# A change to a kernel

A Trainium2 kernel in raw Bass. Each change is traced through the code before it is run; then its result is given, and at the end why.

## The inputs

From the reference program:

~~~python
kernel_name = 'mk_adaln_ffn_d1_seqx_r4_e95f4a'
_drawn_inputs = setup_inputs
def setup_inputs(seed: int=0):
    np.random.seed(seed)
    _w = jnp.asarray
    def _rec_inputs():
        import jax
        import jax.numpy as jnp
        _rk = jax.random.key(seed)
        x = -7.109e-05 + 0.9999 * jax.random.normal(jax.random.fold_in(_rk, 1), (64, 64, 1024), jnp.float32)
        _lenS = 64 - jax.random.randint(jax.random.fold_in(_rk, 7), (64,), 0, max(1, 64 // 4) + 1, jnp.int32)
        _lenS2 = 64 - jax.random.randint(jax.random.fold_in(_rk, 8), (64,), 0, max(1, 64 // 4) + 1, jnp.int32)
        itok_B_0_15 = jax.random.randint(jax.random.fold_in(_rk, 11), (64,), 0, 16, jnp.int32)
        return (x, itok_B_0_15)
    x, itok_B_0_15 = _rec_inputs()
    def _L0_cond_setup():
        import jax, jax.numpy as jnp
        import numpy as np
        B, C, T = (64, 64, 1024)
        S, D = (16, 64)
        key = jax.random.key(seed)
        k1, k2, k3 = jax.random.split(key, 3)
        x = jax.random.normal(k1, (B, C, T), dtype=jnp.float32)
        condition = jax.random.randint(k2, (B,), 0, S, dtype=jnp.int64)
        bound = float(np.sqrt(6.0 / C))
        weights = jax.random.uniform(k3, (S, C, D), dtype=jnp.float32, minval=-bound, maxval=bound)
        return {'x': x, 'condition': condition, 'weights': weights}
    _L0_cond_all = _L0_cond_setup()
    _L0_cond_in = {k: v for k, v in _L0_cond_all.items() if k in ('weights',)}
    del _L0_cond_all
    def _L0_ffn_setup():
        import jax, jax.numpy as jnp
        import numpy as np
        BATCH, SEQ, D = (2, 512, 1024)
        K, TOPK, RANK = (64, 16, 16)
        ALPHA = 32.0
        SCALING = ALPHA / RANK
        key = jax.random.key(seed)
        k1, k2, k3, k4 = jax.random.split(key, 4)
        x = jax.random.normal(k1, (BATCH, SEQ, D), dtype=jnp.float32)
        A = jax.random.normal(k2, (K, RANK, D), dtype=jnp.float32) * 0.02
        B = jax.random.normal(k3, (K, D, RANK), dtype=jnp.float32) * 0.02
        Wr = jax.random.normal(k4, (K, D), dtype=jnp.float32) * 0.02
        return {'x': x, 'A': A, 'B': B, 'Wr': Wr}
    _L0_ffn_all = _L0_ffn_setup()
    _L0_ffn_in = {k: v for k, v in _L0_ffn_all.items() if k in ('A', 'B', 'Wr')}
    del _L0_ffn_all
    return {'x': x, 'itok_B_0_15': itok_B_0_15, 'L0_cond_weights': _L0_cond_in['weights'], 'L0_ffn_A': _L0_ffn_in['A'], 'L0_ffn_B': _L0_ffn_in['B'], 'L0_ffn_Wr': _L0_ffn_in['Wr']}
def setup_inputs(seed=0):
    import zlib
    import numpy as np
    out = dict(_drawn_inputs(seed))
    spreads = {}
    factors = {}
    for name, (base, spread) in spreads.items():
        noise = np.random.default_rng([zlib.crc32(name.encode()), seed]).standard_normal(out[name].shape)
        drawn = base * np.exp(spread * noise) if base else spread * noise
        out[name] = jnp.asarray(drawn.astype(out[name].dtype))
    for name, factor in factors.items():
        out[name] = (out[name] * factor).astype(out[name].dtype)
    return out
~~~

## The kernel

This version passes the check below. Parts that the changes do not touch are left out, as marked.

~~~python
from collections import deque
from contextlib import ExitStack
import concourse.bass as bass
from concourse import mybir
F32 = mybir.dt.float32
F32R = mybir.dt.float32r
I32 = mybir.dt.int32
ALU = mybir.AluOpType
AXIS = mybir.AxisListType
ACT = mybir.ActivationFunctionType
NS = 4
# ... lines 12 to 17 stand in the diff
FIRST = ["P2", "P1", "P5", "P3", "P6", "P7", "P4"]
SECOND = ["Q2", "Q1", "Q6", "Q7", "Q4", "Q5", "Q3"]
USES1 = ["y21", "y11", "T1", "y22", "T2", "T3", "T4"]
# ... lines 21 to 26 stand in the diff
         4: ((4, 1), (5, 1)), 5: ((6, 1), (7, 1))}
# ... lines 28 to 33 stand in the diff
    if m == 1:
        return [("T1", c) for c in LATE[j]]
# ... lines 36 to 41 left out
        return [("T3", c) for c in (((0, 1), (2, 3), (), ()) if s == 0 else EARLY)[j]]
    if m == 5:
# ... lines 44 to 51 stand in the diff
    at, before, holder, nth = {}, {}, {}, {}
    def take(name, s, c):
        k = spare.popleft()
        at[name, s, c], before[name, s, c], holder[k] = k, holder.get(k), (name, s, c)
        nth[name, s, c] = len(nth) + 1
    def give(name, s):
        spare.extend(at[name, s, c] for c in range(4))
    for c in range(4):
        take("y21", 0, c)
    for s in range(NS):
        for m in range(7):
            for j in range(4):
                if s == 0 and m >= 5:
                    for k in (NO + 4, NO + 5):
                        if k in spare:
                            spare.remove(k)
                for name, c in splits_first(s, m, j):
                    take(name, s, c)
                if j == 3:
                    give(USES1[m], s)
# ... lines 72 to 81 stand in the diff
    last = {k: [key for key, place in at.items() if place == k and key[1] == 0][-1] for k in (NO + 4, NO + 5)}
    return at, before, nth, last
AT, BEFORE, NTH, LAST_XO = places()
def tile_done(s, m, j):
# ... lines 86 to 91 stand in the diff
    return 5 + COND0_ORDER.index((i, a))
def rows_all(s, r, a):
    return 4 if (s, r, a) == (0, 0, 1) else rows_number(s, 4 * r + 3, a)
# ... lines 95 to 101 stand in the diff
        def sb(name, shape, dt):
            return ctx.enter_context(nc.sbuf_tensor(name, shape, dt))
        def pb(name, shape):
            return ctx.enter_context(nc.psum_tensor(name, shape, F32))
        def sem(name):
            return ctx.enter_context(nc.semaphore(name))
        R = sb("R", [128, 2, 8, 512], F32)
        Cq = sb("Cq", [128, 4, 4, 512], F32)
        Op = sb("Op", [128, NO, 2, 512], F32R)
        Wt = sb("Wt", [128, NW, 2, 512], F32R)
        Q = sb("Q", [128, 8, 1024], F32)
# ... lines 113 to 115 left out
        Ox = sb("Ox", [128, 4, 2, 512], F32R)
# ... lines 117 to 134 left out
        Pb = pb("Pb", [128, 4, 512])
# ... lines 136 to 142 stand in the diff
        a_s, a_sc, a_exp, a_sg, a_wr = sem("a_s"), sem("a_sc"), sem("a_exp"), sem("a_sg"), sem("a_wr")
        v_lo = {name: sem(f"v_lo_{name}") for name in [*USES1, "y12", *USES2]}
        v_wlo = sem("v_wlo")
        v_prod = {name: sem(f"v_{name}") for name in ("P1", "P6", "P7", "P4")}
        v_t1, v_t2, v_t3, v_t4 = sem("v_t1"), sem("v_t2"), sem("v_t3"), sem("v_t4")
        v_asum = sem("v_asum")
# ... lines 149 to 154 stand in the diff
        l_x0 = [[sem(f"l_x0{i}{a}") for a in range(2)] for i in range(8)]
        l_x1 = [sem(f"l_x1{n}") for n in range(4)]
        l_an = [[sem(f"l_an{i}{t}") for t in range(2)] for i in range(8)]
        l_b = [sem(f"l_b{i}") for i in range(4)]
        l_xc = [sem(f"l_xc{i}") for i in range(2)]
        l_w = [sem(f"l_w{i}") for i in range(8)]
        l_q = [sem(f"l_q{i}") for i in range(8)]
# ... lines 162 to 167 stand in the diff
        Wa = xc[:, 0, :].rearrange("p (v d) -> p v d", d=64)
        Sw = SG[:, 0, :].rearrange("p (c k) -> p c k", k=64)
        banks = [Cb[:, 0, :], Cb[:, 1, :], S[:, :], T[:, :, :].rearrange("p a n -> p (a n)")]
        def y(k, lo, hi):
            return R[:, k // 2, 4 * (k % 2) + lo:4 * (k % 2) + hi, :]
        def s2_place(s, c):
# ... lines 174 to 185 stand in the diff
            return y(k, c, c + 1)[:, 0, :]
        def unit_source(n):
            m, j = n // 4, n % 4
            if m < 7:
                return (Q[:, j, 512:1024], Q[:, j, 0:512], Cq[:, 2, j, :], Q[:, j, 512:1024], Q[:, j, 0:512],
                        Q[:, j + 4, 0:512], Q[:, j + 4, 512:1024])[m]
            return (u[:, j, :], BR[:, 0, j, :], BR[:, 0, j, :], BR[:, 1, j, :], u[:, j, :], BR[:, 0, j, :],
                    BR[:, 2, j, :])[m - 7]
# ... lines 194 to 214 stand in the diff
        def x0_load(e, i, a):
            e.dma_start(x0[i][:, 512 * a:512 * a + 512], xf[128 * i:128 * i + 128, 512 * a:512 * a + 512]
                        ).then_inc(l_x0[i][a], 16)
        def x1_load(e, n):
            lo, b = 2 * (n % 2), n // 2
            e.dma_start(raws[lo // 2].rearrange("p (i a) n -> p i a n", a=2)[:, 0:2, 1, 256 * b:256 * b + 256],
                        xf[128 * lo:128 * lo + 256, 512 + 256 * b:768 + 256 * b].rearrange("(i p) n -> p i n", p=128)
                        ).then_inc(l_x1[n], 16)
        def an_load(e, i, a, n=1):
            e.dma_start(Q[:, i, 512 * a:512 * (a + n)], A[i, :, 512 * a:512 * (a + n)]).then_inc(l_an[i][a], 16)
        @block.sync
        def _(e):
# ... lines 227 to 241 stand in the diff
                e.dma_start(Wd[n], f(Wt[:, n % NW, :, :]).rearrange("p a b -> p (a b)")).then_inc(o_t[n % NW], 16)
            def cond_weights(s, half):
                e.load(which_regs, cnd[0:1, 16 * s + 8 * half:16 * s + 8 * half + 8])
                which = [e.snap(r, min_val=0, max_val=15) for r in which_regs]
                for b in range(8):
                    i, h = 4 * half + b // 2, b % 2
                    e.wait_ge(p_cond, rows_number(s - 1, i, 0 if s > 1 or i < 4 else 1))
# ... lines 249 to 251 left out
            def x_load(s, i):
                k, n = i % 2, 8 * s + i
                if i >= 2:
                    e.wait_ge(p_cond, rows_number(s, i - 2, 0))
                elif s > 1:
                    e.wait_ge(p_cond, rows_number(s - 1, 6 + i, 0))
                else:
                    e.wait_ge(*operand_used(*LAST_XO[NO + 4 + k]))
                e.dma_start(xc[:, k, :], xf[128 * n:128 * n + 128, :]).then_inc(l_xc[k], 16)
            def q_load(s, i):
                n = 8 * s + i
                e.dma_start(Q[:, i, :], xf[128 * n:128 * n + 128, :]).then_inc(l_q[i], 16)
            def q_store(s, i, lo, hi):
                n = 8 * s + i
                e.dma_start(of[128 * n:128 * n + 128, lo:hi], Q[:, i, lo:hi]).then_inc(o_q[i], 16)
# ... lines 267 to 269 left out
            e.dma_start(Q[0:64, 0, 512:1024], A[0, 0:64, 512:1024]).then_inc(l_an[0][1], 16)
# ... lines 271 to 289 left out
            for s in range(NS):
                more = s + 1 < NS
# ... lines 292 to 305 stand in the diff
                            q_load(0, j)
                        if s == 0 and 24 <= step < 28:
                            e.wait_ge(v_wlo, 25 + j)
                            q_load(0, 4 + j)
                        if more and step in (16, 20):
                            cond_weights(s + 1, (step - 16) // 4)
                        if more and step in (24, 26):
                            x_load(s + 1, (step - 24) // 2)
# ... lines 314 to 333 stand in the diff
            e.memset(wbd[:, :, :], 0.0).then_inc(g_zero, 1)
        @block.tensor
        def _(e):
            def cond_half(s, src, i, a):
# ... lines 338 to 342 left out
                                 wbd[:, i, :], start=True, stop=True)
# ... lines 344 to 350 stand in the diff
                if s:
                    e.wait_ge(l_t[k], w_landed(n))
                else:
                    e.wait_ge(v_wlo, n + 1)
                for c in range(4):
                    if j == 0:
                        e.wait_ge(v_lo[USES1[m]], 4 * s + c + 1)
                    for a, z in ((0, 0), (0, 1), (1, 0)):
                        t = e.matmul(Pb[:, j, :], Wt[:, k, a, 128 * c:128 * c + 128], part((USES1[m], s, c), z),
                                     start=fresh and (c, a, z) == (0, 0, 0), stop=(c, a) == (3, 1),
                                     skip_group_check=not fresh)
                    if j == 3 or c == 3:
                        t.then_inc(p_first, 1)
            def head():
                for n, (c, a, z) in enumerate(HEAD):
                    if a:
                        e.wait_ge(v_wlo, 1)
                    else:
                        e.wait_ge(a_whi, 1)
                    if z:
                        e.wait_ge(v_lo["y21"], c + 1)
                    else:
                        e.wait_ge(a_hi, c + 1)
                    t = e.matmul(Pb[:, 0, :], Wt[:, 0, a, 128 * c:128 * c + 128], part(("y21", 0, c), z),
                                 start=n == 0, stop=n == 11)
                t.then_inc(p_first, 1)
            def second(s, m, i):
# ... lines 378 to 384 stand in the diff
                        if s:
                            e.wait_ge(l_t[k], w_landed(n))
                        else:
                            e.wait_ge(v_wlo, n + 1)
                    for a, z in ((0, 0), (0, 1), (1, 0)):
                        t = e.matmul(Pb[:, i, :], part((USES2[m], s, c), a)[:, 128 * i:128 * i + 128], Wt[:, k, z, :],
                                     start=fresh and (c, a, z) == (0, 0, 0), stop=(c, a) == (3, 1),
# ... lines 392 to 397 stand in the diff
                    for z in (1, 0):
                        t = e.matmul(S[:, :], WrT[:, 4 * a + c, :], part((name, s, c), z),
# ... lines 400 to 405 left out
            for c in range(4):
# ... lines 407 to 413 left out
                t.then_inc(p_cond, 1)
            for s in range(NS):
                more = s + 1 < NS
                for m in range(7):
                    for j in range(4):
# ... lines 419 to 453 left out
                        if s == 0:
                            for i, a in COND0.get(4 * m + j, ()):
                                if i >= 4 and a == 0:
                                    e.wait_ge(v_wbd, 2 * i + 2)
# ... lines 458 to 466 stand in the diff
                            e.wait_ge(l_xc[k % 2], 16 * (4 * s + k // 2 + 1 + (k % 2 == 0)))
                            for a in (1, 0):
                                cond_half(s + 1, xc[:, k % 2, :], k, a)
        @block.scalar
        def _(e):
            def place_free(key):
                if BEFORE[key]:
                    e.wait_ge(*operand_used(*BEFORE[key]))
                elif AT[key] == NO + 4:
                    e.wait_ge(v_wbd, 16)
                elif NO <= AT[key] < NO + 4:
# ... lines 478 to 483 stand in the diff
                    e.wait_ge(o_t[n % NW], 16 * (n // NW))
                e.copy(Wt[:, n % NW, 0, :], unit_source(n)).then_inc(a_whi, 1)
            def cond_copy(s, i, a):
                v = rows_number(s, i, a)
                e.wait_ge(p_cond, v)
                if s:
                    e.wait_ge(v_lo["T4"], 4 * s)
                    if s == 1 and i >= 4:
                        e.wait_ge(v_s4, 4)
                e.copy(R[:, i // 4, 4 * a:4 * a + 4, 128 * (i % 4):128 * (i % 4) + 128],
# ... lines 494 to 513 left out
            def hi_second(name, s, c):
                place_free((name, s, c))
                if name == "y21":
                    e.wait_ge(a_rows, rows_all(s, 0, 1))
                elif name == "G11":
                    e.wait_ge(v_gate[3], 4 * s + c + 1)
                elif name == "S2":
                    e.wait_ge(v_s2, 4 * s + c + 1)
                elif name == "S3":
                    e.wait_ge(v_s3, 4 * s + c + 1)
                elif name == "G22":
# ... lines 525 to 532 stand in the diff
            x1_load(e, 3)
            e.dma_start(Q[64:128, 0, 512:1024], A[0, 64:128, 512:1024]).then_inc(l_an[0][1], 16)
            x0_load(e, 0, 0)
            e.wait_ge(g_zero, 1)
            e.copy(nm[:, :], sS[:, 0:4])
# ... lines 538 to 544 left out
            for c in range(4):
                place_free(("y21", 0, c))
                e.wait_ge(p_cond, c + 1)
# ... lines 548 to 553 left out
            for c in range(4):
                e.wait_ge(v_lo["y21"], c + 1)
                e.copy(R[:, 0, 4 + c, :], banks[c]).then_inc(a_rows, 1)
# ... lines 557 to 562 left out
            e.copy(WrT[:, :, 0:64], Sw).then_inc(a_wr, 1)
            for s in range(NS):
                more = s + 1 < NS
                for m, name in enumerate(FIRST):
                    for j in range(4):
                        if s == 0:
# ... lines 569 to 571 left out
                            elif m < 5:
                                e.wait_ge(v_asum, 4 * j + (0, 1, 4, 3, 2)[m])
                            elif m == 6:
                                e.wait_ge(l_b[3], 16)
# ... lines 576 to 581 stand in the diff
                            if h:
                                e.wait_ge(p_gturn, h)
# ... lines 584 to 586 left out
                        if (m, j) in ((1, 0), (3, 0 if s else 1)):
# ... lines 588 to 591 left out
                            e.copy(sS[:, :], S[:, :]).then_inc(a_s, 1)
                        if (m, j) in ((1, 1), (3, 1 if s else 2)):
# ... lines 594 to 597 left out
                            e.copy(sc[:, :, :], T[:, :, 64:128]).then_inc(a_sc, 1)
                        if (m, j) in ((2, 3), (4, 3) if s else (5, 0)):
# ... lines 600 to 603 left out
                            elif h == 0:
                                e.wait_ge(v_wr, 1)
                            e.copy(SG[:, h % 2, :], T[:, :, :].rearrange("p a n -> p (a n)")).then_inc(a_sg, 1)
# ... lines 607 to 613 stand in the diff
                            e.copy(Cq[:, {"P2": 1, "P1": 0, "P5": 3, "P3": 2}[name], j, :], Pb[:, j, :]
                                   ).then_inc(a_prod[name], 1)
                        if s == 0:
# ... lines 617 to 623 stand in the diff
                                e.wait_ge(l_b[0], 16)
                            elif m == 1:
                                e.wait_ge(v_bsum["T2b"], i + 1)
                            elif m == 2:
                                e.wait_ge(v_bsum["T3b"], 1 + i // 2)
                            elif m == 3:
                                e.wait_ge(v_bsum["T4b"], i + 1)
                            elif m == 4:
                                e.wait_ge(v_bsum["T1b"], i + 1)
                            elif m == 5:
                                e.wait_ge(l_b[2], 16)
                            unit_hi(32 + step)
                        for name, c in splits_second(s, m, i):
                            hi_second(name, s + (name == "y21"), c)
                        if more and step in (SPREAD if s == 0 else range(2, 24, 3)):
                            k = SPREAD.index(step) if s == 0 else step // 3
                            for a in (1, 0):
                                cond_copy(s + 1, k, a)
        @block.vector
        def _(e):
            def add(to, one, two, on, op=ALU.add):
                e.tensor_tensor(to, one, two, op).then_inc(on, 1)
# ... lines 646 to 651 stand in the diff
            def sum_t1(s):
                e.wait_ge(v_lo["y11"], 4 * s + 4)
                e.wait_ge(a_rows, rows_all(s, 1, 0))
                add(y(0, 0, 4), y(2, 0, 4), y(0, 0, 4), v_t1, ALU.subtract)
            def sum_t2(s, c):
                e.wait_ge(v_lo["T1"], 4 * s + c + 1)
                e.wait_ge(a_rows, rows_all(s, 1, 1))
                add(y(0, c, c + 1), y(3, c, c + 1), y(0, c, c + 1), v_t2, ALU.subtract)
            def sum_t3(s):
                e.wait_ge(v_lo["y12"], 4 * s + 4)
                add(y(2, 0, 4), y(3, 0, 4), y(2, 0, 4), v_t3, ALU.subtract)
            def sum_t4(s, lo, hi):
                e.wait_ge(v_t2, 4 * s + hi)
                add(y(1, lo, hi), y(1, lo, hi), y(0, lo, hi), v_t4, ALU.subtract)
            def sums_a(j):
# ... lines 667 to 673 left out
                e.wait_ge(v_wlo, 5 + j)
                add(A11, S1, A11, v_asum, ALU.subtract)
                e.wait_ge(v_asum, 4 * j + 3)
                e.wait_ge(v_wlo, 1 + j)
                add(A12, A12, A11, v_asum, ALU.subtract)
            def gated(s, q, j, h):
# ... lines 680 to 688 left out
                add(Cq[:, q, j, :], Cq[:, q, j, :], SG[:, h, :], v_gate[q], ALU.mult)
            def sum_s2(s, c):
                e.wait_ge(v_gate[0], 4 * s + c + 1)
                e.wait_ge(v_gate[3], 4 * s + c + 1)
                if s == 0:
                    e.wait_ge(v_t3, 1)
                elif s == 1:
                    e.wait_ge(v_wlo, 45 + c)
                add(s2_place(s, c), Cq[:, 0, c, :], Cq[:, 3, c, :], v_s2, ALU.subtract)
            def cond_first(half):
                e.load(first_regs, cnd[0:1, 8 * half:8 * half + 8])
                which = [e.snap(r, min_val=0, max_val=15) for r in first_regs]
# ... lines 701 to 729 left out
            def top_c(h):
# ... lines 731 to 735 left out
                e.tensor_reduce(den[:, :], Ex, AXIS.X, ALU.add).then_inc(v_top, 1)
# ... lines 737 to 745 left out
            def drain_first(s, m, j):
                name, P = FIRST[m], Pb[:, j, :]
                if name == "P1":
                    e.wait_ge(a_prod["P1"], 4 * s + j + 1)
                    e.wait_ge(a_prod["P2"], 4 * s + j + 1)
                    add(Cq[:, 1, j, :], P, Cq[:, 1, j, :], v_prod["P1"])
                elif name in v_prod:
                    q = {"P6": 2, "P7": 3, "P4": 0}[name]
                    e.wait_ge(p_first, tile_done(s, m, j))
                    e.wait_ge(a_prod[{"P6": "P3", "P7": "P5", "P4": "P1"}[name]], 4 * s + j + 1)
                    add(Cq[:, q, j, :], P, Cq[:, q, j, :], v_prod[name])
            def drain_second(s, m, i):
                name = SECOND[m]
                tile, half = INTO[name][0] + i, INTO[name][1]
                to = Q[:, tile, 512 * half:512 * half + 512]
# ... lines 761 to 768 stand in the diff
            for c in range(4):
                lo("y21", 0, c)
# ... lines 771 to 778 left out
            for s in range(NS):
                for m in range(7):
                    for j in range(4):
# ... lines 782 to 786 left out
                        if m != 4:
# ... lines 788 to 793 stand in the diff
                            else:
                                sums_a(2)
                        elif s == 0 and (m, j) == (1, 1):
                            sums_a(3)
                        elif m == 2:
                            sum_t2(s, j)
                        elif m == 3:
# ... lines 801 to 823 left out
                        elif m == 6:
                            lo("G12", s, j)
# ... lines 826 to 832 left out
                        drain_first(s, m, j)
# ... lines 834 to 840 stand in the diff
                            unit_lo(32 + step)
                            if m == 2:
                                e.wait_ge(v_wlo, 29 + c)
                                e.wait_ge(v_bsum["T2b"], c + 1)
                                add(u[:, c, :], u[:, c, :], BR[:, 0, c, :], v_bsum["T4b"], ALU.subtract)
                            if step in (3, 4, 5, 6):
                                n = step - 3
                                e.wait_ge(v_wlo, 33 + n)
                                e.wait_ge(v_bsum["T3b"], 1 + n // 2)
                                add(BR[:, 0, n, :], BR[:, 0, n, :], BR[:, 1, n, :], v_bsum["T2b"])
                            elif step in (15, 16, 17, 18):
                                n = step - 15
                                e.wait_ge(v_wlo, 37 + n)
                                e.wait_ge(v_bsum["T4b"], n + 1)
                                add(BR[:, 0, n, :], BR[:, 2, n, :], BR[:, 0, n, :], v_bsum["T1b"], ALU.subtract)
                        if m == 0:
                            gated(s, 0, c, 0)
                            lo("G11", s, c)
                            e.wait_ge(v_gate[0], 4 * s + c + 1)
                            e.wait_ge(v_gate[1], 4 * s + c + 1)
                            add(q[0], q[0], q[1], v_s1)
                            if c == 3:
# ... lines 863 to 869 stand in the diff
                                    sum_s2(s, c + 1)
                                e.wait_ge(v_lo["G11"], 4 * s + c + 1)
                                e.wait_ge(v_s2, 4 * s + c + 1)
                                add(q[3], q[1], s2_place(s, c), v_s3, ALU.subtract)
                            elif m == 3:
                                e.wait_ge(v_lo["G12"], 4 * s + c + 1)
                                e.wait_ge(v_lo["S2"], 4 * s + c + 1)
                                add(q[2], q[2], s2_place(s, c), v_s4, ALU.subtract)
                        elif s + 1 < NS:
                            lo("y21", s + 1, c)
                        drain_second(s, m, c)
def kernel(x, itok_B_0_15, L0_cond_weights, L0_ffn_A, L0_ffn_B, L0_ffn_Wr):
# ... lines 882 to 893 left out
    for name, a in given.items():
        a = np.ascontiguousarray(a)
        arrays[f"in_{name}"] = a
        args.append(nc.dram_tensor(f"in_{name}", a.shape, mybir.dt.from_np(a.dtype), kind="ExternalInput").ap())
    args.append(nc.dram_tensor("out_0", (64, 64, 1024), F32, kind="ExternalOutput").ap())
# ... lines 899 to 901 left out
~~~

## The check

Each version is built for the chip and then run in the instruction-level simulator with its race detector on. The run must end, and the outputs must be finite and agree with the reference within bounds. A version can fail by a data race, a semaphore race, a deadlock, NaN or inf, wrong values, a read of memory that it has not written, or a refusal by the build. The simulator fills memory that was never written with NaN and refuses most reads of bytes that still belong to an earlier tile.

## Change 1, to the kernel above

~~~diff
--- before.py
+++ after.py
@@ -12,6 +12,7 @@
 NW = 9
 NO = 8
 UNITS = 56
+BASE = [0, 56, 115, 174, 233]
 WARM = 11
 SPREAD = [1, 3, 4, 7, 16, 18, 20, 22]
 SENT = -3.4028234663852886e38
@@ -21,6 +22,10 @@
 USES2 = ["G12", "G11", "S2", "S3", "G22", "S1", "S4"]
 CHAIN = {"P5", "P3", "P7", "P4", "Q6", "Q7", "Q4", "Q3"}
 INTO = {"Q2": (4, 0), "Q1": (4, 0), "Q6": (4, 1), "Q7": (0, 1), "Q4": (0, 0), "Q5": (0, 1), "Q3": (4, 1)}
+FORMS = ["b11", "b21", "t2", "t1", "t3", "b22", "t4"]
+BANK2 = [2, 0, 2, 1, 2, 1, 2]
+INTO2 = [(0, 0), (0, 0), (0, 1), (1, 1), (1, 1), (0, 1), (1, 0)]
+MADE = [0, 6, 1, 4, 2, 3, 5]
 HEAD = [(0, 0, 0), (0, 0, 1), (1, 0, 0), (1, 0, 1), (2, 0, 0), (0, 1, 0), (1, 1, 0), (2, 0, 1), (3, 0, 0), (2, 1, 0),
         (3, 1, 0), (3, 0, 1)]
 COND0 = {0: ((0, 0), (1, 0)), 1: ((2, 0), (3, 0)), 2: ((4, 0), (5, 0)), 3: ((6, 0), (7, 0)),
@@ -28,6 +33,8 @@
 COND0_ORDER = [t for step in range(6) for t in COND0[step]]
 EARLY, LATE = ((0, 1), (2,), (3,), ()), ((), (0,), (1,), (2, 3))
 NONE = ((), (), (), ())
+def steps(s, m):
+    return 7 if s and m == 6 else 4
 def splits_first(s, m, j):
     if m == 0:
         return [("y11", c) for c in (((), (), (0, 1), (2, 3)) if s == 0 else EARLY)[j]]
@@ -44,8 +51,12 @@
         return [("T4", c) for c in EARLY[j]]
     return [("G12", j)]
 def splits_second(s, m, c):
-    if m < 6:
+    if m < 5 or m == 5 and s == 0:
         return [(USES2[m + 1], c)]
+    if m == 5:
+        return [("S4", k) for k in ((0,), (1, 2), (3,), (4,))[c]]
+    if s:
+        return [("S4", c + 5)] if c < 2 else [("y21", c - 2)] if c < 6 and s + 1 < NS else []
     return [("y21", c)] if s + 1 < NS else []
 def places():
     spare = deque([*range(NO), NO + 4, NO + 5])
@@ -72,10 +83,12 @@
                 if (m, j) == (3, 0 if s else 1):
                     give("y12", s)
         for m in range(7):
-            for i in range(4):
+            for i in range(steps(s, m)):
                 for name, c in splits_second(s, m, i):
                     take(name, s + (name == "y21"), c)
-                if i == 3:
+                if s and m == 6:
+                    spare.append(at["S4", s, i])
+                elif i == 3:
                     give(USES2[m], s)
         if s == 0:
             spare.extend(range(NO, NO + 4))
@@ -86,6 +99,21 @@
     return 49 * s + 7 * m + (j + 1 if j < 3 else 7)
 def chunk_done(s, m, c):
     return 49 * s + 7 * m + 4 + c
+def form_done(s, k):
+    return 7 * (s - 1) + k + 1
+def split_done(name, s, c):
+    return 4 * s + c + 1 if name != "S4" or s == 0 else 7 * s - 3 + c + 1
+def out_done(s, m, i, r=0):
+    if s == 0:
+        return 4 * m + i + 1
+    base = 28 + 35 * (s - 1)
+    return base + (28 + i if m == 6 else 20 + 2 * i + r if m == 5 else 4 * m + i) + 1
+def unit_use(n):
+    s = max(s for s in range(NS) if BASE[s] <= n)
+    return s, n - BASE[s]
+def unit_kept(n):
+    s, i = unit_use(n)
+    return i + 4 if s and i >= 52 else i
 def rows_number(s, i, a):
     if s:
         return 16 * s + 2 * i + 2 - a
@@ -95,7 +123,7 @@
 def f(t):
     return t.bitcast(F32)
 def adaln_ffn(nc, x, cond, wts, A, B, Wr, ident, out):
-    Wd = nc.dram_tensor("Wd", (UNITS, 128, 1024), F32, kind="Internal").ap()
+    Wd = nc.dram_tensor("Wd", (UNITS + 7, 128, 1024), F32, kind="Internal").ap()
     xf = x.rearrange("b c t -> (b c) t")
     of = out.rearrange("b c t -> (b c) t")
     with ExitStack() as ctx:
@@ -136,7 +164,7 @@
         Cb = pb("Cb", [128, 2, 512])
         S = pb("S", [128, 512])
         T = pb("T", [128, 4, 128])
-        p_first, p_second, p_cond = sem("p_first"), sem("p_second"), sem("p_cond")
+        p_first, p_second, p_cond, p_two = sem("p_first"), sem("p_second"), sem("p_cond"), sem("p_two")
         p_score, p_sturn, p_gturn = sem("p_score"), sem("p_sturn"), sem("p_gturn")
         a_hi, a_whi, a_rows = sem("a_hi"), sem("a_whi"), sem("a_rows")
         a_prod = {name: sem(f"a_{name}") for name in ("P2", "P1", "P5", "P3")}
@@ -149,6 +177,8 @@
         v_bsum = {name: sem(f"v_{name}") for name in ("T1b", "T2b", "T3b", "T4b")}
         v_gate = [sem(f"v_gate{q}") for q in range(4)]
         v_s1, v_s2, v_s3, v_s4 = sem("v_s1"), sem("v_s2"), sem("v_s3"), sem("v_s4")
+        v_two, v_twow, v_twolo = sem("v_two"), sem("v_twow"), sem("v_twolo")
+        a_twohi = sem("a_twohi")
         v_out, v_top, v_wbd, v_wr = sem("v_out"), sem("v_top"), sem("v_wbd"), sem("v_wr")
         g_zero = sem("g_zero")
         l_cn, l_id, l_wr = sem("l_cn"), sem("l_id"), sem("l_wr")
@@ -162,6 +192,8 @@
         o_q = [sem(f"o_q{i}") for i in range(8)]
         l_t = [sem(f"l_t{i}") for i in range(NW)]
         o_t = [sem(f"o_t{i}") for i in range(NW)]
+        o_two = [sem("o_two0"), sem("o_two1")]
+        o_form = [sem("o_form0"), sem("o_form1")]
         block = ctx.enter_context(nc.Block())
         raws = [BR[:, 0], BR[:, 1], BR[:, 2], u]
         x0 = [raws[i // 2][:, 2 * (i % 2):2 * (i % 2) + 2, :].rearrange("p a b -> p (a b)") for i in range(8)]
@@ -174,12 +206,29 @@
             return u[:, c, :] if s else R[:, 1, 4 + c, :]
         def part(key, a):
             k = AT[key]
+            if key[0] == "S4" and key[1]:
+                return (Op[:, k, a, :] if k < NO else Ox[:, k - NO, a, :]).rearrange("p (c n) -> p c n", n=256)
             return Op[:, k, a, :] if k < NO else Ox[:, k - NO, a, :] if k < NO + 4 else Xo[:, k - NO - 4, a, :]
+        def quarter(block, name):
+            c, n = {"b11": (0, 0), "b12": (0, 1), "b21": (1, 0), "b22": (1, 1), "t1": (0, 1), "t2": (0, 0),
+                    "t3": (1, 1), "t4": (1, 0)}[name]
+            return block[:, 2 * c:2 * c + 2, 256 * n:256 * n + 256]
+        def weight2(k):
+            c, n = [(0, 0), (1, 0), (1, 1), (0, 0), (0, 1), (1, 0), (1, 1)][k]
+            return raws[2][:, 2 * c:2 * c + 2, 256 * n:256 * n + 256]
+        def made(k, a):
+            at = 2 * (MADE.index(k) % 2) + a
+            return u[:, at, :].rearrange("p (c n) -> p c n", n=256)
+        def out2(r):
+            t, n = INTO2[r]
+            return Q[:, 4 + 2 * n:6 + 2 * n, 512 + 256 * t:768 + 256 * t]
         def source(name, s, c):
             if s == 0 and name == "y21":
                 return banks[c]
             if name == "S2":
                 return s2_place(s, c)
+            if name == "S4" and s:
+                return quarter(Cq[:, 2 if FORMS[c][0] == "b" else 3, :, :], FORMS[c])
             if name in ("G12", "G22", "G11", "S1", "S3", "S4"):
                 return Cq[:, {"G12": 2, "G22": 1, "G11": 3, "S1": 0, "S3": 3, "S4": 2}[name], c, :]
             k = {"y11": 0, "T1": 0, "T2": 0, "y21": 1, "T4": 1, "y12": 2, "T3": 2, "y22": 3}[name]
@@ -194,21 +243,28 @@
         def w_landed(n):
             return 16 * len([i for i in range(UNITS, n + 1) if i % NW == n % NW])
         def w_used(n):
-            s, m, j = n // UNITS, n % UNITS // 4, n % 4
+            s, i = unit_use(n)
+            if s and i >= 52:
+                return p_two, form_done(s, i - 52)
+            m, j = i // 4, i % 4
             return (p_first, tile_done(s, m, j)) if m < 7 else (p_second, chunk_done(s, m - 7, j))
         def operand_used(name, s, c):
             if name == "y12":
                 return p_score, 7 * s + 4 + c
             if name in USES1:
                 return p_first, chunk_done(s, USES1.index(name), c)
+            if name == "S4" and s:
+                return p_two, form_done(s, c)
             return p_second, chunk_done(s, USES2.index(name), c)
         def bank_read(s, m, j, second):
             if second and m or not second and not m:
                 s, m, second = (s, m - 1, True) if second else (s - 1, 6, True)
             else:
                 m, second = (6, False) if second else (m - 1, False)
+            if second and m == 6 and s:
+                return v_out, (out_done(s, 6, 1), out_done(s, 6, 5), out_done(s, 6, 6), out_done(s, 5, 3, 1))[j]
             if second:
-                return v_out, 28 * s + 4 * m + j + 1
+                return v_out, out_done(s, m, j, 1)
             return (v_prod if FIRST[m] in v_prod else a_prod)[FIRST[m]], 4 * s + j + 1
         def an_landed(i, a):
             return (l_an[i][0], 16) if i >= 4 else (l_an[i][a], 32 if (i, a) == (0, 1) else 16)
@@ -227,15 +283,18 @@
             which_regs = [e.alloc_register(f"w{b}") for b in range(8)]
             loaded = [UNITS]
             def weights_load(used):
-                while loaded[0] < NS * UNITS and loaded[0] - NW < used:
+                while loaded[0] < BASE[NS] and loaded[0] - NW < used:
                     n = loaded[0]
                     k, had = n % NW, n - NW
                     e.wait_ge(*w_used(had))
                     if had < UNITS:
                         e.wait_ge(o_t[k], 16 * (had // NW + 1))
-                    if n < 2 * UNITS:
-                        e.wait_ge(o_t[n % UNITS % NW], 16 * (n % UNITS // NW + 1))
-                    e.dma_start(f(Wt[:, k, :, :]).rearrange("p a b -> p (a b)"), Wd[n % UNITS]).then_inc(l_t[k], 16)
+                    i = unit_kept(n)
+                    if n < BASE[2] and i < UNITS:
+                        e.wait_ge(o_t[i % NW], 16 * (i // NW + 1))
+                    elif n < BASE[2]:
+                        e.wait_ge(o_form[MADE.index(i - UNITS) % 2], 16 * (MADE.index(i - UNITS) // 2 + 1))
+                    e.dma_start(f(Wt[:, k, :, :]).rearrange("p a b -> p (a b)"), Wd[i]).then_inc(l_t[k], 16)
                     loaded[0] += 1
             def unit_store(n):
                 e.wait_ge(v_wlo, n + 1)
@@ -292,14 +351,25 @@
                 for m in range(7):
                     for j in range(4):
                         step = 4 * m + j
-                        weights_load(UNITS * s + step)
+                        weights_load(BASE[s] + step)
+                        if s == 1 and 2 <= step < 9:
+                            k = MADE[step - 2]
+                            e.wait_ge(v_twolo, step - 1)
+                            e.dma_start(Wd[UNITS + k], u[:, 2 * (step % 2):2 * (step % 2) + 2, :].rearrange(
+                                "p a b -> p (a b)")).then_inc(o_form[step % 2], 16)
                         if s == 0 and 6 <= step < 10:
                             q = 9 - step
                             e.wait_ge(a_rows, max(rows_all(0, q // 2, 0), rows_all(0, q // 2, 1)))
                             e.dma_start(raws[q].rearrange("p a b -> p (a b)"),
                                         B[(1, 1, 0, 0)[q], (0, 1, 1, 0)[q]]).then_inc(l_b[q], 16)
                         if s and 8 <= step < 16:
-                            e.wait_ge(o_q[step - 8], (16 if step < 12 else 32) * s)
+                            if step < 12:
+                                e.wait_ge(o_q[step - 8], 16 * s)
+                            else:
+                                e.wait_ge(o_q[step - 8], 16 * s + 16)
+                                if s > 1:
+                                    n = (step - 12) // 2
+                                    e.wait_ge(o_two[n], (32, 16)[n] * (s - 1))
                             q_load(s, step - 8)
                         if s == 0 and 16 <= step < 20:
                             e.wait_ge(v_wlo, 17 + j)
@@ -314,20 +384,29 @@
                         if s == 0:
                             unit_store(4 + step)
                 for m, name in enumerate(SECOND):
-                    for i in range(4):
+                    for i in range(steps(s, m)):
                         step = 4 * m + i
-                        weights_load(UNITS * s + 28 + 4 * m)
+                        weights_load(BASE[s] + 28 + 4 * m + (i if s and m == 6 else 0))
                         if s == 0 and m < 6:
                             unit_store(32 + step)
                         if more and step in (SPREAD if s == 0 else range(2, 24, 3)):
                             k = SPREAD.index(step) if s == 0 else step // 3
                             if k + 2 < 8:
                                 x_load(s + 1, k + 2)
-                        if name in ("Q1", "Q5", "Q3"):
-                            e.wait_ge(v_out, 28 * s + step + 1)
+                        if s and m == 6:
+                            if i in (1, 5, 6):
+                                e.wait_ge(v_out, out_done(s, 6, i))
+                                n, lo, hi = {1: (0, 512, 768), 5: (1, 512, 1024), 6: (0, 768, 1024)}[i]
+                                row = 128 * (8 * s + 4 + 2 * n)
+                                e.dma_start(of[row:row + 256, lo:hi].rearrange("(i p) n -> p i n", p=128),
+                                            Q[:, 4 + 2 * n:6 + 2 * n, lo:hi]).then_inc(o_two[n], 16)
+                        elif name in ("Q1", "Q5", "Q3"):
+                            e.wait_ge(v_out, out_done(s, m, i))
                             q_store(s, INTO[name][0] + i, 512 if name == "Q3" else 0, 512 if name == "Q1" else 1024)
             for i in range(8):
-                e.wait_ge(o_q[i], (16 if i < 4 else 32) * NS)
+                e.wait_ge(o_q[i], 16 * NS + (16 if i >= 4 else 0))
+            e.wait_ge(o_two[0], 32 * (NS - 1))
+            e.wait_ge(o_two[1], 16 * (NS - 1))
         @block.gpsimd
         def _(e):
             e.memset(sS[:, :], 0.0).then_inc(g_zero, 1)
@@ -344,7 +423,7 @@
                 t.then_inc(p_cond, 1)
             def first(s, m, j):
                 fresh = FIRST[m] not in CHAIN
-                n = UNITS * s + 4 * m + j
+                n = BASE[s] + 4 * m + j
                 k = n % NW
                 if s or m:
                     e.wait_ge(*bank_read(s, m, j, False))
@@ -378,7 +457,7 @@
                 fresh = SECOND[m] not in CHAIN
                 e.wait_ge(*bank_read(s, m, i, True))
                 for c in range(4):
-                    n = UNITS * s + 28 + 4 * m + c
+                    n = BASE[s] + 28 + 4 * m + c
                     k = n % NW
                     if i == 0:
                         e.wait_ge(v_lo[USES2[m]], 4 * s + c + 1)
@@ -392,6 +471,23 @@
                                      skip_group_check=not fresh)
                     if i == 3 or c == 3:
                         t.then_inc(p_second, 1)
+            def two(s, k):
+                at = (BASE[s] + 52 + k) % NW
+                e.wait_ge(v_lo["S4"], split_done("S4", s, k))
+                e.wait_ge(l_t[at], w_landed(BASE[s] + 52 + k))
+                if k == 0:
+                    e.wait_ge(v_out, out_done(s, 5, 2, 1))
+                elif k in (2, 4, 5, 6):
+                    e.wait_ge(v_out, out_done(s, 6, {2: 0, 4: 2, 5: 3, 6: 4}[k]))
+                for i in range(2):
+                    for c in range(2):
+                        for a, z in ((0, 0), (0, 1), (1, 0)):
+                            t = e.matmul(Pb[:, BANK2[k], 256 * i:256 * i + 256],
+                                         part(("S4", s, k), a)[:, c, 128 * i:128 * i + 128],
+                                         Wt[:, at, z, 256 * c:256 * c + 256],
+                                         start=k in (0, 1, 3) and (i, c, a, z) == (0, 0, 0, 0),
+                                         stop=(c, a) == (1, 1), skip_group_check=True)
+                t.then_inc(p_two, 1)
             def score(name, s, a, begin):
                 for c in range(4):
                     e.wait_ge(v_lo[name], 4 * s + c + 1)
@@ -458,9 +554,12 @@
                                 e.wait_ge(l_x0[i][a], 16)
                                 cond_half(0, x0[i], i, a)
                 for m in range(7):
-                    for i in range(4):
+                    for i in range(steps(s, m)):
                         step = 4 * m + i
-                        second(s, m, i)
+                        if s and m == 6:
+                            two(s, i)
+                        else:
+                            second(s, m, i)
                         if more and step in (SPREAD if s == 0 else range(2, 24, 3)):
                             k = SPREAD.index(step) if s == 0 else step // 3
                             e.wait_ge(l_w[k], 32 * (s + 1))
@@ -478,6 +577,12 @@
                     e.wait_ge(v_wlo, UNITS)
             def hi(name, s, c):
                 e.copy(part((name, s, c), 0), source(name, s, c)).then_inc(a_hi, 1)
+            def made_hi(n):
+                k = MADE[n]
+                if n >= 2:
+                    e.wait_ge(o_form[n % 2], 16 * (n // 2))
+                    e.wait_ge(v_twow, (0, 0, 0, 1, 2, 3, 4)[n])
+                e.copy(made(k, 0).bitcast(F32R), weight2(k)).then_inc(a_twohi, 1)
             def unit_hi(n):
                 if n >= NW:
                     e.wait_ge(*w_used(n - NW))
@@ -525,8 +630,12 @@
                     e.wait_ge(v_gate[1], 4 * s + c + 1)
                 elif name == "S1":
                     e.wait_ge(v_s1, 4 * s + c + 1)
+                elif name == "S4" and s == 0:
+                    e.wait_ge(v_s4, c + 1)
+                elif name == "S4" and FORMS[c][0] == "b":
+                    e.wait_ge(v_s4, 4 * s + 4)
                 elif name == "S4":
-                    e.wait_ge(v_s4, 4 * s + c + 1)
+                    e.wait_ge(v_two, 4 * s - 4 + {"t3": 1, "t2": 2, "t1": 3, "t4": 4}[FORMS[c]])
                 hi(name, s, c)
             e.dma_start(Wa, wts).then_inc(l_xc[0], 16)
             x1_load(e, 1)
@@ -576,6 +685,8 @@
                             unit_hi(n)
                         for key in splits_first(s, m, j):
                             hi_first(key[0], s, key[1])
+                        if s == 1 and 4 * m + j < 7:
+                            made_hi(4 * m + j)
                         if (m, j) in ((1, 3), (3, 3) if s else (4, 0)):
                             h = 2 * s + (m > 1)
                             e.wait_ge(v_top, 10 * h + 3)
@@ -607,7 +718,7 @@
                         if name in a_prod:
                             e.wait_ge(p_first, tile_done(s, m, j))
                             if s:
-                                e.wait_ge(v_lo["S4"], 4 * s - 3 + j)
+                                e.wait_ge(v_lo["S4"], split_done("S4", s - 1, j if s == 1 else 6))
                             elif name == "P3":
                                 e.wait_ge(v_wlo, 9 + j)
                                 e.wait_ge(v_asum, 4 * j + 3)
@@ -617,7 +728,7 @@
                             for i, a in COND0.get(4 * m + j, ()):
                                 cond_copy(0, i, a)
                 for m in range(7):
-                    for i in range(4):
+                    for i in range(steps(s, m)):
                         step = 4 * m + i
                         if s == 0 and m < 6:
                             if m == 0:
@@ -646,6 +757,35 @@
             def lo(name, s, c):
                 e.wait_ge(a_hi, NTH[name, s, c])
                 add(part((name, s, c), 1), source(name, s, c), f(part((name, s, c), 0)), v_lo[name], ALU.subtract)
+            def made_lo(n):
+                k = MADE[n]
+                e.wait_ge(a_twohi, n + 1)
+                add(made(k, 1).bitcast(F32R), weight2(k), made(k, 0), v_twolo, ALU.subtract)
+                a11, a12, a21, a22 = (raws[2][:, 2 * c:2 * c + 2, 256 * h:256 * h + 256]
+                                      for h in range(2) for c in range(2))
+                if n == 1:
+                    add(a21, a11, a21, v_twow, ALU.subtract)
+                elif n == 2:
+                    e.wait_ge(v_twolo, 3)
+                    e.wait_ge(v_twow, 1)
+                    add(a22, a22, a21, v_twow, ALU.subtract)
+                    e.wait_ge(v_twow, 2)
+                    add(a11, a22, a11, v_twow)
+                    add(a12, a12, a22, v_twow, ALU.subtract)
+            def sums_two(s, n):
+                b, t = Cq[:, 2, :, :], Cq[:, 3, :, :]
+                if n == 0:
+                    e.wait_ge(v_s4, 4 * s + 4)
+                    e.wait_ge(v_lo["S3"], 4 * s + 4)
+                    add(quarter(t, "t3"), quarter(b, "b22"), quarter(b, "b12"), v_two, ALU.subtract)
+                elif n == 1:
+                    e.wait_ge(v_two, 4 * s - 3)
+                    add(quarter(t, "t2"), quarter(t, "t3"), quarter(b, "b11"), v_two)
+                elif n == 2:
+                    add(quarter(t, "t1"), quarter(b, "b12"), quarter(b, "b11"), v_two, ALU.subtract)
+                else:
+                    e.wait_ge(v_two, 4 * s - 2)
+                    add(quarter(t, "t4"), quarter(b, "b21"), quarter(t, "t2"), v_two, ALU.subtract)
             def unit_lo(n):
                 e.wait_ge(a_whi, n + 1)
                 add(Wt[:, n % NW, 1, :], unit_source(n), f(Wt[:, n % NW, 0, :]), v_wlo, ALU.subtract)
@@ -761,8 +901,17 @@
                 e.wait_ge(p_second, tile_done(s, m, i))
                 e.wait_ge(l_q[tile], 16 * (s + 1))
                 if name in ("Q1", "Q5", "Q3"):
-                    e.wait_ge(v_out, 28 * s + 4 * {"Q1": 0, "Q5": 3, "Q3": 2}[name] + i + 1)
+                    e.wait_ge(v_out, out_done(s, {"Q1": 0, "Q5": 3, "Q3": 2}[name], i))
                 add(to, Pb[:, i, :], to, v_out)
+                if s and name == "Q5":
+                    to = Q[:, 4 + i, 512:1024]
+                    e.wait_ge(v_out, out_done(s, 2, i))
+                    add(to, Pb[:, i, :], to, v_out)
+            def drain_two(s, r):
+                e.wait_ge(p_two, form_done(s, r))
+                before = {1: 0, 4: 3, 5: 2}
+                e.wait_ge(v_out, out_done(s, 6, before[r]) if r in before else out_done(s, 5, 1 if r in (0, 6) else 3, 1))
+                add(out2(r), Pb[:, BANK2[r], :].rearrange("p (i n) -> p i n", n=256), out2(r), v_out)
             first_regs = [e.alloc_register(f"v{b}") for b in range(8)]
             e.wait_ge(l_cn, 16)
             cond_first(0)
@@ -788,6 +937,8 @@
                             for name, c in splits_first(s, m, j):
                                 if (name, m) != ("G12", 6):
                                     lo(name, s, c)
+                        if s == 1 and 4 * m + j < 7:
+                            made_lo(4 * m + j)
                         if m == 0 and j == 3:
                             if s:
                                 sum_t1(s)
@@ -834,7 +985,12 @@
                         if (s, m, j) == (0, 0, 3):
                             sum_t1(0)
                 for m in range(7):
-                    for c in range(4):
+                    for c in range(steps(s, m)):
+                        if s and m == 6:
+                            for name, k in splits_second(s, m, c):
+                                lo(name, s + (name == "y21"), k)
+                            drain_two(s, c)
+                            continue
                         step = 4 * m + c
                         q = [Cq[:, k, c, :] for k in range(4)]
                         if s == 0 and m < 6:
@@ -863,7 +1019,10 @@
                                 e.wait_ge(v_s1, 4 * s + 1)
                                 sum_s2(s, 0)
                         elif m < 6:
-                            lo(USES2[m + 1], s, c)
+                            for name, k in splits_second(s, m, c):
+                                lo(name, s, k)
+                            if s and (m, c) in ((4, 1), (4, 2), (4, 3), (5, 0)):
+                                sums_two(s, 4 * m + c - 17)
                             if m == 1:
                                 if c < 3:
                                     e.wait_ge(v_s1, 4 * s + c + 2)
~~~

### Trace

1. The hunks in order.
- Constants: `BASE`, `FORMS`, `BANK2`, `INTO2` and `MADE` are added.
- Schedule: `steps` gives 7 for s≥1, m=6. `splits_second` and `places` give S4 seven operands for s≥1.
- Counters: `form_done`, `split_done`, `out_done`, `unit_use` and `unit_kept` are added. `tile_done` and `chunk_done` stay as context.
- Memory: DRAM `Wd` grows to 63 units.
- Semaphores: `p_two`, `v_two`, `v_twow`, `v_twolo`, `a_twohi`, `o_two` and `o_form` are added.
- Views: `part` of S4, `quarter` (`Cq`), `weight2` (`raws[2]`), `made` (`u`) and `out2` (`Q`).
- `w_used`, `operand_used` and `bank_read` follow the new counters.
- Sync: new weight indices, seven stores of forms at s=1, and new `Q` load guards and output stores.
- Tensor: `two` replaces `second` at m=6 for s≥1, on `Pb` banks 0, 1, 2 with `p_two`.
- Scalar: `made_hi`, S4 waits, and the product-copy guard.
- Vector: `made_lo`, `sums_two`, `drain_two`, and a second add for Q5.

2. Unit numbers. s=0 uses 0..55. Each later s uses 52 ordinary units and 7 forms, 59 in all, so the bases 56, 115, 174, 233 agree. For n=108, `unit_use` gives (1, 52) and `unit_kept` gives 56. For n=114 it gives 62, the last row of 63. In bounds.

3. S4 counts. `v_lo["S4"]` gains 4 at s=0. `split_done("S4", 1, 0)` = 7-3+0+1 = 5, and c=6 gives 11. For s=2, c=0 the value is 12. The splits issue 0; 1,2; 3; 4 at m=5 and 5, 6 at m=6, in order, with y21 0..3 at steps 2..5. These counts hold.

4. `v_out` counts. For s≥1 the adds are 20 (m<5), 8 (m=5, two each) and 7 (m=6), 35 in all. `out_done(1,6,6)` = 28+34+1 = 63, and s=2 begins at base 63. These hold.

5. `p_two` counts. One increment per `two`, seven per s, so `form_done(2,0)` = 8 is right.

6. `two` on PSUM. k=0 starts bank 2 after `out_done(s, 5, 2, 1)`. k=2, 4, 5, 6 wait for the drain of forms 0, 2, 3, 4. The start flag is set only at i=0. The Trainium skill's PSUM page says that a first matmul clears the written bits of the whole 2 KiB bank, so the i=1 half finds clear bits and overwrites. When k=2 returns to bank 2 without start, it adds to form 0's data (r=0 goes to `INTO2` (0,0), r=2 to (0,1)), and later k=4 and k=6 add on. Banks 0 (k=1) and 1 (k=3, then k=5) act likewise. The waits order each drain before the next write to the same bank.

7. `p_second` counts. Was the removal of `second` at m=6 carried into this semaphore? The increment is `if i == 3 or c == 3:` then `t.then_inc(p_second, 1)`. For i=0, 1, 2 that is one each, for i=3 it is four, so seven per m. At s=0 all seven m run: 49. At s=1 the loop has `if s and m == 6: two(s, i)`, whose only increment is `t.then_inc(p_two, 1)`. So s=1 adds 6·7 = 42, and the total is 91.

8. The readers. `drain_second` keeps `e.wait_ge(p_second, tile_done(s, m, i))`, and `tile_done` is still `49 * s + 7 * m + (j + 1 if j < 3 else 7)`.
- s=0, m=0, i=0: waits 1, and the count there is 1.
- s=1, m=0, i=0: waits 50, and the count after that tile is 50.
- s=1, m=5, i=3: waits 49+35+7 = 91, and the count is 91.
- s=2, m=0, i=0: waits 99, while the count after that tile is 92.

9. Can the tensor queue run ahead to 99? In s=2 the four tiles of m=0 bring it to 98. The next is `second(2, 1, 0)`, which begins with `e.wait_ge(*bank_read(s, m, i, True))`. With m=1 and second true, `bank_read` gives (2, 0, True), so it waits for `v_out` ≥ `out_done(2, 0, 0, 1)` = 63+0+1 = 64. `v_out` stands at 28+35 = 63 after s=1, and the add that makes 64 is `drain_second(2, 0, 0)`, which itself waits for 99. The vector queue needs the 99th tensor increment, and the tensor queue needs the 64th vector add. Neither can move.

10. Could an unprinted line supply the seven missing increments? Those lines are unchanged from a version in which 49 per s came from `second` alone and the constants 49·s matched it. An extra increment there would have put the old counts out, so that route closes.

11. Other users of the same formula. `w_used` and `operand_used` return `p_second, chunk_done(...)`. At s=2, m=0, c=0 `chunk_done` gives 98+4+0+1−1 = 102, against a real count of 95, so weight reloads and slot reuse also overshoot by 7, and by 14 at s=3. An overshooting wait blocks; it admits no early access.

12. Is there a race before s=2? At s=1 the forms are built in `u`, and sync stores them with `o_form`. `made_hi` waits for `o_form` of form n-2, so n=5 and n=6 have no scalar waiter; `sum_s2(1, c)` later writes `u` after only `v_wlo` 45+c. Is the store's read of `u` finished? The last store is issued at step 8. `drain_second(1, 0, 0)` waits for `l_q[4]` ≥ 32, from a load issued on the same queue at step 12, before `sum_s2(1, 0)`. The Trainium skill's DMA page says that on one engine's queue a later descriptor's completion guarantees that an earlier one has finished reading, and both transfers span 128 partitions, 16 engines each. The read is therefore ordered on that account, though no wait on `o_form` shows it, and a stricter detector could report it. It remains a possible race.

13. `made_lo` against `weight2`. n=1 rewrites a21 after its own `a_twohi` wait; the subtraction reads `weight2(6)`, which is a22, untouched then. n=2 waits for `v_twolo` 3 and `v_twow` 1 before rewriting a22. `made_hi` at n=3..6 waits for `v_twow` 1..4, so it reads finished forms. Closed.

14. Weighing. The `p_second` shortfall is certain on every schedule: s=1 yields 42 increments and s=2 expects 49, and the cycle in step 9 cannot break. The unwaited store in `u` comes earlier in program order but has an ordering argument by queue. The forecast is that the run stops at the start of the second half of s=2 with the vector and tensor engines waiting on each other.

Verdict before the run: it deadlocks (chance of passing: 3 in 100).

### Result

The version deadlocked.

~~~text
DeadlockException: Deadlock detected!
simulate(): machine quiescent with 6 timeline(s) still parked — deadlock:
  Core 0: PE waits for DVE, DVE waits for PE.
  Core 0: PE is stuck at I-4049 (EventSemaphore, just before kernel.py:469): v_out (Sem160) is 63 and must be >= 64. DVE I-8520 (TensorTensor, kernel.py:756) would add 1, but comes 1 instruction after I-8519, where DVE is stuck; 69 more instructions would add to it.
  Core 0: DVE is stuck at I-8519 (EventSemaphore, just before kernel.py:756): p_second (Sem101) is 98 and must be >= 99. PE I-4067 (Matmult, kernel.py:469) would add 1, but comes 15 instructions after I-4049, where PE is stuck; 76 more instructions would add to it.
  Core 0: PL is stuck at I-9235 (EventSemaphore, just after kernel.py:413): barrier_Pool_Activation_PE_DVE_SP_gather (Sem96) is 0 and must be >= 4. SP I-9232 (Drain) would add 1, but comes 126 instructions after I-1044, where SP is stuck; 3 more instructions would add to it.
  Core 0: ACT is stuck at I-6572 (TensorCopy, kernel.py:579): v_s2 (Sem153) is 8 and must be >= 9. DVE I-8554 (TensorTensor, kernel.py:756) would add 1, but comes 22 instructions after I-8519, where DVE is stuck; 7 more instructions would add to it.
  Core 0: SP is stuck at I-1044 (DMACopy, kernel.py:297): p_second (Sem101) is 98 and must be >= 102. PE I-4067 (Matmult, kernel.py:469) would add 1, but comes 15 instructions after I-4049, where PE is stuck; 76 more instructions would add to it.
~~~

## Trying a fix

Steps 7 to 9 found this: DVE needs `p_second` 99 at 98, while PE needs `v_out` 64 at 63. `two` must supply the seven increments lost per s. Doing it there also serves SP's 102 and every other `tile_done` or `chunk_done` reader, leaving `p_first` counts alone.

~~~diff
--- before.py
+++ after.py
@@ -488,4 +488,6 @@
                                          start=k in (0, 1, 3) and (i, c, a, z) == (0, 0, 0, 0),
                                          stop=(c, a) == (1, 1), skip_group_check=True)
+                            if (i, c, a, z) == (1, 1, 0, 1):
+                                t.then_inc(p_second, 1)
                 t.then_inc(p_two, 1)
             def score(name, s, a, begin):
~~~

Seven calls of `two` now add seven, so `p_second` reaches 98 after s=1 and 105 after m=0 of s=2, as the formulas expect. The increment sits on the matmul before the one that raises `p_two`; printed readers of form results use `p_two`, so none is released early. All increments come from the tensor queue in order. Later passes have never run, and the `u` store of step 12 could still surface, but s=1 ran past it. Chance of passing: 82 in 100.

The patched version passed the check.

The run confirms that the whole program ends with right values and no race report, but it was not run on a chip. The patch cures the fault: each s again gives 49, and the waits in `drain_second`, `w_used` and `operand_used` match them. "lost per s" is true for s≥1 only. The price is that at m=6 `p_second` rises one matmul before a form ends. Another place to mend is those three readers' counts.

## Why change 1 failed

A wait must not ask for a count that the increments ahead of it cannot reach. The rule comes from the code and the message. In the first kernel `second` ran at m=6 for every s, and its seven increments there kept `49 * s` true in `tile_done` and `chunk_done`. The waits are program semaphores, so a chip would hang too (not run).

The trace in hindsight. The forecast was right, and steps 7 to 9 decided it. Step 11's overshoot is the wait in which SP stood.

Step 12 is false in "after only `v_wlo` 45+c": `sum_s2` also waits for `v_gate[0]` and `v_gate[3]` at 4·s+c+1. Its possible race was not reported, though the patched version adds no wait on `o_form`. Its queue argument holds for transfers spread over the same 16 engines: within one ring a later packet's write comes after an earlier packet's read, and `drain_second(1, 0, 0)` waits for the later load.

Step 10 argued past left-out lines from the old 49; the message confirms it.

To carry over. When a phase is moved to another routine with its own semaphore, recount the old semaphore over every repetition and check each wait formula that still assumes the old total; here the first bad value appears one repetition after the removal.
